# A change to a kernel

A Trainium2 kernel in raw Bass. Each change is traced through the code before it is run; then its result is given, and at the end why.

## The inputs

From the reference program:

~~~python
kernel_name = 'mk_decoder_postln_d1_seqx_r2_e54a83'
~~~

The reference program's inputs, by name, type and shape:

~~~text
x: float32 [2, 2048, 512]
ctx_512: float32 [2, 77, 256]
L0_attn_norm_w: float32 [512]
L0_attn_in_proj_w: float32 [6160, 512]
L0_attn_conv_w: float32 [5120, 4]
L0_attn_conv_b: float32 [5120]
L0_attn_dt_bias: float32 [16]
L0_attn_A_log: float32 [16]
L0_attn_D_skip: float32 [16]
L0_attn_gnorm_w: float32 [1024]
L0_attn_out_proj_w: float32 [512, 1024]
L0_xattn_Wq: float32 [512, 1024]
L0_xattn_Wk: float32 [256, 1024]
L0_xattn_Wv: float32 [256, 1024]
L0_xattn_Wo: float32 [1024, 512]
L0_xattn_bo: float32 [512]
L0_ffn_ln1_g: float32 [512]
L0_ffn_ln1_b: float32 [512]
L0_ffn_w1: float32 [2048, 512]
L0_ffn_b1: float32 [2048]
L0_ffn_ln2_g: float32 [2048]
L0_ffn_ln2_b: float32 [2048]
L0_ffn_w2: float32 [512, 2048]
L0_ffn_b2: float32 [512]
~~~

## The kernel

This version passes the check below. Parts that the changes do not touch are left out, as marked.

~~~python
from contextlib import ExitStack
import numpy as np
import concourse.bass as bass
from concourse import mybir
F32 = mybir.dt.float32
F16 = mybir.dt.float16
BF16 = mybir.dt.bfloat16
ALU = mybir.AluOpType
ACT = mybir.ActivationFunctionType
AX = mybir.AxisListType
P = 128
NC = 4
T = NC * P
DM = 512
KD = DM // P
DI = 1024
KI = DI // P
H = 16
HD = 64
G = 128
PAIRS = H // 2
TILES = 5
FILLS = TILES + 1
# ... lines 24 to 27 left out
WSCALE = 256.0
EPS = 1e-5
FAR = -3e38
SERIES = [1 / 13, 1 / 11, 1 / 9, 1 / 7, 1 / 5, 1 / 3]
def mixer(nc, x_d, norm_d, winT_d, conv_d, convb_d, dtb_d, alog_d, dskip_d, gnorm_d, woutT_d, cum_d, ecum_d, w_d, x1_d, B, NB):
    NBLK = B * NB
    N = NBLK * PAIRS
    ctx = ExitStack()
    with ctx:
# ... lines 37 to 40 left out
        bank = {n: ctx.enter_context(nc.psum_tensor("m_" + n, [P, 512], F32))
                for n in ("pj0", "pj1", "tp0", "tp1", "sc0", "sc1", "psY", "psI")}
        pj = [bank["pj0"], bank["pj1"]]
# ... lines 44 to 51 stand in the diff
        wolo = sb("wolo", [P, KI, DM], F16)
        xs = [sb(f"xs{i}", [P, 2, KD, T], F16) for i in range(2)]
        xin = sb("xin", [P, NC, DM])
        ybuf = sb("ybuf", [P, KI, T])
        yhl = sb("yhl", [P, 2, KI, T], F16)
# ... lines 57 to 71 left out
        cumB = sb("cumB", [P, 2, T])
        dec = sb("dec", [P, 2, T])
# ... lines 74 to 77 left out
        tabs = {n: sb(n, [P, H * NC]) for n in
                ("u", "nu", "nab", "rel", "v", "rc", "s1", "sq", "po", "a", "ws")}
        tabs["d2"] = tabs["nu"]
        both = {n: sb(n, [P, 2, H * NC]) for n in ("dt", "ncum", "w", "dl")}
        cumT = sb("cumT", [H * NC, P])
        ecumT = sb("ecumT", [H * NC, P])
        ident, tri, sfx, ones = (sb(n, [P, P]) for n in ("ident", "tri", "sfx", "ones"))
# ... lines 85 to 87 left out
        nw = sb("nw", [P, KD])
# ... lines 89 to 93 left out
        dsk = sb("dsk", [P, H])
        skip = sb("skip", [P, PAIRS])
        half = sb("half", [P, NC])
        ss, vr, rs, vr2, rs2, vr3, rs3 = (sb(n, [P, NC]) for n in ("ss", "vr", "rs", "vr2", "rs2", "vr3", "rs3"))
        st6 = sb("st6", [P, NC, 6])
        mv = sb("mv", [P, NC, 2])
        S = {n: sem("m_" + n) for n in (
# ... lines 101 to 107 stand in the diff
            if count > 0:
                eng.wait_ge(S[name], count)
        def per_head(t, it):
            at = it % PAIRS * 2 * NC
            return t[:, it // PAIRS % 2, at:at + 2 * NC].rearrange("p (h c) -> p c h", c=NC).unsqueeze(3).broadcast_to([P, NC, 2, HD])
        def chp(t):
            return t[:, :].rearrange("p (c h d) -> p c h d", c=NC, h=2)
        def column(name, it, h, c):
            at = it % PAIRS * 2 * NC + h * NC + c
            return both[name][:, it // PAIRS % 2, at:at + 1]
# ... lines 118 to 126 left out
        def split_matmul(eng, out, ahi, alo, bhi, blo, n):
            for k in range(n):
                eng.matmul(out, ahi(k), bhi(k), start=(k == 0), stop=False)
                eng.matmul(out, ahi(k), blo(k), start=False, stop=False)
                mm = eng.matmul(out, alo(k), bhi(k), start=False, stop=(k == n - 1))
            return mm
        block = ctx.enter_context(nc.Block())
        @block.sync
        def _(sp):
# ... lines 136 to 139 left out
            def stage_in(n):
                after(sp, "lo_cut", (n - 1) * FILLS)
                for t in range(FILLS):
                    col = col_of(n, t)
                    sp.dma_start(stage[n % 2][:, t, :].rearrange("p (k n) -> p k n", k=KD), win[:, :, col:col + P]).then_inc(S[f"staged{n % 2}"], 16)
            def stage_out(s):
                sp.wait_ge(S["lo_cut"], (PAIRS - 1 + s) * FILLS)
                sp.dma_start(stage[s][:, 0:KD, :], wout[:, s]).then_inc(S[f"staged{s}"], 16)
            def keep_weights(n):
                sp.wait_ge(S["lo_cut"], (n + 1) * FILLS)
                sp.dma_start(w_d[n], wp[n % 2][:, :, :, :, :].rearrange("p i s k n -> p (i s k n)")).then_inc(S["w_out"], 16)
            def load_weights(m):
                sp.wait_ge(S["pj_full"], (m - 1) * FILLS)
                if m < PAIRS + 2:
                    sp.wait_ge(S["w_out"], 16 * PAIRS)
                sp.dma_start(wp[m % 2][:, :, :, :, :].rearrange("p i s k n -> p (i s k n)"), w_d[m % PAIRS]).then_inc(S[f"w_in{m % 2}"], 16)
            def load_x(blk):
# ... lines 157 to 163 stand in the diff
            def spread_decay(it):
                after(sp, "yst", it * 2)
                for h in range(2):
                    at = (it % PAIRS * 2 + h) * NC
                    row = ecum_d[it // PAIRS % 2, at:at + NC, :].rearrange("r l -> (r l)")
                    sp.dma_start(ecB[h * HD:(h + 1) * HD, :], row.partition_broadcast(HD)).then_inc(S["ecum_in"], 16)
            def pass_cum(blk):
# ... lines 171 to 179 stand in the diff
            load_x(0)
            sp.dma_start(nw[:, :], norm_d).then_inc(S["const_in"], 16)
            sp.dma_start(stage_dt[:, :, :], win[:, :, DTCOL:NPROJ]).then_inc(S["dt_staged"], 16)
            for dst, src in ((cw[:, :, :], conv_d), (cb[:, :], convb_d), (gw[:, :], gnorm_d),
# ... lines 184 to 225 left out
        def _(pool):
# ... lines 227 to 250 left out
            def state(it):
                after(pool, "yi_full", it)
                after(pool, "h", it * 8)
                if it // PAIRS % NB == 0:
                    pool.memset(hc[:, 0, :], 0.0).then_inc(S["hc0"], 1)
                else:
                    pool.tensor_copy(hc[:, 0, :], hst[:, it % PAIRS, :]).then_inc(S["hc0"], 1)
            def select(it):
                pool.wait_ge(S["cum_in"], it * 16 + 16)
                square = cumB[:, :, :].rearrange("p h (c l) -> p (h c) l", c=NC)
                pool.affine_select(out=square, in_=square, compare_op=ALU.is_ge, fill=FAR, base=0,
                                   pattern=[[0, 2 * NC], [1, P]], channel_multiplier=-1).then_inc(S["masked"], 1)
# ... lines 263 to 275 left out
            def norm_power(blk, c):
                pool.wait_ge(S["ln_v"], blk * NC + c + 1)
                pool.tensor_tensor(rs3[:, c:c + 1], vr3[:, c:c + 1], half[:, 0:1], ALU.pow).then_inc(S["ln_r"], 1)
# ... lines 279 to 283 left out
            for it in range(N):
                blk, j = it // PAIRS, it % PAIRS
                n, more, ends = it + 1, it + 1 < N, j == 0 and blk > 0
                state(it)
                if more:
                    head(n, 0)
                if ends:
                    add_square(it - 1)
# ... lines 292 to 307 stand in the diff
                        head(n, 2)
                    if it:
                        add_square(it - 1)
                if more:
                    tail(n, 2)
                    head(n, 3)
                    tail(n, 3)
# ... lines 315 to 330 stand in the diff
                norm_power(NBLK - 1, c)
        @block.tensor
        def _(pe):
            def project(n, t):
                slot = n % 2
# ... lines 336 to 343 left out
                else:
                    pe.wait_ge(S["evac"], n * TILES + t - 1)
                if n < PAIRS:
# ... lines 347 to 380 stand in the diff
                for c in range(NC):
                    mm = pe.matmul(psI[:, c:c + 1], sqsum[:, c * P:(c + 1) * P], ones[:, 0:1], start=True, stop=True)
                mm.then_inc(S["ss_full"], 1)
# ... lines 384 to 406 stand in the diff
            sums(0)
            for t in range(3, FILLS):
                project(0, t)
            for it in range(N):
                blk, j = it // PAIRS, it % PAIRS
                X = xbc[it % 2]
                more, ends = it + 1 < N, j == 0 and blk > 0
                next_too = blk + 1 < NBLK
                def feat(t, c):
                    return X[:, t * T + c * P:t * T + (c + 1) * P]
                def turn(t, dst, full):
                    for c in range(NC):
                        tr = pe.transpose(dst[:, c * P:(c + 1) * P], feat(t, c), ident[:, :])
# ... lines 420 to 427 stand in the diff
                turn(1, tp[1], "b0T")
                if more:
                    project(it + 1, 0)
# ... lines 431 to 448 stand in the diff
                    mm.then_inc(S["sc_full"], 1)
                pe.wait_ge(S["b_evac"], it * 2 + 2)
                for c in range(NC):
                    for h in range(2):
                        mm = pe.matmul(tp[1][:, c * P + h * HD:c * P + (h + 1) * HD], bn[:, h, c * P:(c + 1) * P],
                                       xw[:, c * P + h * HD:c * P + (h + 1) * HD], start=True, stop=True)
                mm.then_inc(S["s_full"], 1)
                if ends:
                    spread_rstd(blk - 1)
# ... lines 458 to 499 stand in the diff
            spread_rstd(NBLK - 1)
            for c in range(NC):
                output(NBLK - 1, c)
        @block.scalar
        def _(act):
            def cut_high(n, t):
                slot = n % 2
                act.wait_ge(S[f"staged{slot}"], 16 * FILLS * (n // 2 + 1))
                if n >= 2:
                    act.wait_ge(S["pj_full"], (n - 1) * FILLS)
                    act.wait_ge(S["w_out"], (n - 1) * 16)
                act.activation(wp[slot][:, t, 0].rearrange("p k n -> p (k n)"), stage[slot][:, t, :], ACT.Copy, scale=WSCALE).then_inc(S["hi_cut"], 1)
            def cut_out_high(s, k):
                act.wait_ge(S[f"staged{s}"], 16 * FILLS * (PAIRS // 2) + 16)
                act.activation(wohi[:, s * KD + k, :], stage[s][:, k, :], ACT.Copy, scale=gws[:, s * KD + k:s * KD + k + 1]).then_inc(S["hi_cut"], 1)
            def evac(n, t):
                g = n * TILES + t
                act.wait_ge(S["pj_full"], n * FILLS + t + 1)
                slot_free(act, n, t)
                after(act, "tail", g - 1 if t % 2 == 0 and t else (g if t == 0 else g - (2 if t == 1 else 1)))
                ch = tile_of(n, t)
                act.activation(raw[t % 2][:, CONV - 1:CONV - 1 + T], pj[t % 2][:, :], ACT.Copy, scale=1 / WSCALE)
                act.activation(xbc[n % 2][:, t * T:(t + 1) * T], pj[t % 2][:, :], ACT.Identity,
                               scale=cw3[:, ch:ch + 1], bias=cb[:, ch:ch + 1]).then_inc(S["evac"], 1)
            def silu(n, t):
                act.wait_ge(S[f"conv{t % 2}"], conv_step(n, t, CONV - 1))
                act.activation(xbc[n % 2][:, t * T:(t + 1) * T], xbc[n % 2][:, t * T:(t + 1) * T], ACT.Silu).then_inc(S["silu"], 1)
# ... lines 527 to 537 left out
                act.activation(sq[j % 2][:, :] if j else sqsum[:, :], ybuf[:, j, :], ACT.Square).then_inc(S["gsq"], 1)
            def turned_back(it, h):
# ... lines 540 to 552 stand in the diff
                for c in range(NC):
                    after(act, "sumsq", blk * NC + c)
                    act.activation(junk[:, :], xin[:, c, :], ACT.Square, accum_out=ss[:, c:c + 1]).then_inc(S["sumsq"], 1)
# ... lines 556 to 562 stand in the diff
                    act.wait_ge(S["lo_cut"], PAIRS * FILLS + 2 * KD)
                after(act, "o_full", blk * NC - NC + c + 1)
                act.activation(yhi[:, :, c * P:(c + 1) * P], ybuf[:, :, c * P:(c + 1) * P], ACT.Copy).then_inc(S["y_hi"], 1)
            def twice(blk):
                act.wait_ge(S["xr_in"], blk * 16 + 16)
                for c in range(NC):
                    act.activation(xr[:, c, :], xr[:, c, :], ACT.Copy, scale=2.0).then_inc(S["xr_two"], 1)
            def exp_u(blk):
                act.wait_ge(S["dt_chain"], blk * CHAIN + 4)
# ... lines 572 to 582 stand in the diff
            act.wait_ge(S["const_in"], 7 * 16)
            for k in range(KD):
                x_high(0, k)
            for t in range(FILLS):
# ... lines 587 to 602 left out
            for it in range(N):
                blk, j = it // PAIRS, it % PAIRS
                n, more, ends = it + 1, it + 1 < N, j == 0 and blk > 0
                next_too = blk + 1 < NBLK
                cut = it + 2 if it + 2 < PAIRS else None
                gate_silu(it)
                silu(it, 4)
# ... lines 610 to 670 stand in the diff
                y_high(NBLK - 1, c)
        @block.vector
        def _(dve):
            def cut_low(n, t):
                slot = n % 2
                dve.wait_ge(S["hi_cut"], n * FILLS + t + 1)
                dve.scalar_tensor_tensor(out=wp[slot][:, t, 1].rearrange("p k n -> p (k n)"), in0=stage[slot][:, t, :], scalar=WSCALE,
                                         in1=wp[slot][:, t, 0].rearrange("p k n -> p (k n)"), op0=ALU.mult, op1=ALU.subtract).then_inc(S["lo_cut"], 1)
# ... lines 679 to 693 left out
            def convolved(n, t):
                for k in range(CONV - 1):
                    conv(n, t, k)
# ... lines 697 to 699 left out
            def scale_input(blk, c):
                dve.wait_ge(S["rstd"], blk + 1)
                dve.tensor_scalar(xin[:, c, :], xin[:, c, :], rs[:, c:c + 1], None, ALU.mult).then_inc(S["x_scaled"], 1)
# ... lines 703 to 716 stand in the diff
                dve.tensor_scalar(tabs["nu"][:, :], tabs["u"][:, :], -1.0, None, ALU.mult).then_inc(S["dt_chain"], 1)
                dve.tensor_scalar(tabs["rel"][:, :], tabs["u"][:, :], 0.0, None, ALU.max).then_inc(S["dt_chain"], 1)
            def dt_minus_abs(blk):
                behind(blk, 2)
                dve.tensor_tensor(tabs["nab"][:, :], tabs["u"][:, :], tabs["nu"][:, :], ALU.min).then_inc(S["dt_chain"], 1)
# ... lines 722 to 736 left out
            def dt_series(blk, i):
                behind(blk, 9 + i)
                dve.scalar_tensor_tensor(out=tabs["po"][:, :], in0=tabs["po"][:, :], scalar=SERIES[i], in1=tabs["sq"][:, :],
                                         op0=ALU.add, op1=ALU.mult).then_inc(S["dt_chain"], 1)
            def dt_log_half(blk):
                behind(blk, 9 + len(SERIES))
                dve.scalar_tensor_tensor(out=tabs["po"][:, :], in0=tabs["po"][:, :], scalar=1.0, in1=tabs["s1"][:, :],
                                         op0=ALU.add, op1=ALU.mult).then_inc(S["dt_chain"], 1)
            def dt_whole(blk):
                behind(blk, 10 + len(SERIES))
                dve.scalar_tensor_tensor(out=both["dt"][:, blk % 2, :], in0=tabs["po"][:, :], scalar=2.0, in1=tabs["rel"][:, :],
                                         op0=ALU.mult, op1=ALU.add).then_inc(S["dt_chain"], 1)
            def dt_times_a(blk):
                behind(blk, 11 + len(SERIES))
                after(dve, "tab_full", blk)
# ... lines 752 to 761 stand in the diff
                after(dve, "y_full", it)
                after(dve, "w_set", it // PAIRS + 1)
                for dst, by in ((xdt, "dt"), (xw, "w")):
                    dve.tensor_tensor(chp(dst), chp(tp[0]), per_head(both[by], it), ALU.mult).then_inc(S["scaled"], 1)
            def gate(it):
                dve.wait_ge(S["ysum"], it + 1)
# ... lines 768 to 774 stand in the diff
                if c == 0:
# ... lines 776 to 778 left out
                for h in range(2):
                    if c:
                        dve.wait_ge(S["h"], it * 8 + 2 * c + h - 1)
                    dst = hc[:, c + 1, h * HD:(h + 1) * HD] if c < NC - 1 else hst[:, it % PAIRS, h * HD:(h + 1) * HD]
                    dve.scalar_tensor_tensor(out=dst, in0=hc[:, c, h * HD:(h + 1) * HD], scalar=column("dl", it, h, c),
                                             in1=tp[1][:, c * P + h * HD:c * P + (h + 1) * HD], op0=ALU.mult, op1=ALU.add).then_inc(S["h"], 1)
            def inner(it):
                dve.wait_ge(S["y_full"], it + 1)
                after(dve, "ysum", it)
                dve.scalar_tensor_tensor(out=xD[:, :], in0=xbc[it % 2][:, 0:T], scalar=skip[:, it % PAIRS:it % PAIRS + 1], in1=psY[:, :],
                                         op0=ALU.mult, op1=ALU.add).then_inc(S["yst"], 1)
            def carried(it):
                dve.wait_ge(S["yi_full"], it + 1)
                dve.wait_ge(S["ecum_in"], it * 32 + 32)
                dve.tensor_tensor(yi[:, :], psI[:, :], ecB[:, :], ALU.mult).then_inc(S["yst"], 1)
            def gate_var(blk):
                dve.wait_ge(S["ss_full"], blk + 1)
                dve.tensor_scalar(vr2[:, :], psI[:, 0:NC], 1 / DI, EPS, ALU.mult, ALU.add).then_inc(S["gvar"], 1)
# ... lines 797 to 803 stand in the diff
                dve.tensor_tensor(ylo[:, :, part], ybuf[:, :, part], yhi[:, :, part], ALU.subtract).then_inc(S["y_lo"], 1)
            def add_input(blk, c):
# ... lines 806 to 816 left out
            def normalise(blk, c):
                dve.wait_ge(S["ln_r"], blk * NC + c + 1)
                dve.tensor_scalar(xr[:, c, :], xr[:, c, :], mv[:, c, 0:1], rs3[:, c:c + 1], ALU.subtract, ALU.mult).then_inc(S["ln_out"], 1)
# ... lines 820 to 851 left out
            dve.wait_ge(S["skip_set"], 2)
# ... lines 853 to 858 stand in the diff
                cut_low(1, t)
            for it in range(N):
                blk, j = it // PAIRS, it % PAIRS
                n, more, ends = it + 1, it + 1 < N, j == 0 and blk > 0
                last, next_too = j == PAIRS - 1, blk + 1 < NBLK
                cut = it + 2 if it + 2 < PAIRS else None
# ... lines 865 to 917 stand in the diff
                    continue
                if last and next_too:
# ... lines 920 to 969 stand in the diff
            scale_y(b, 0)
            scale_y(b, 1)
            y_low(b, 0)
# ... lines 973 to 982 left out
CHAIN = 9 + len(SERIES) + 3
M_CTX = 77
# ... lines 985 to 987 left out
KF = DF // P
PW = 2 * M_CTX
PER_BANK = 3
# ... lines 991 to 995 left out
def attention_ffn(nc, x1_d, ctxT_d, wq_d, wk_d, wv_d, wo_d, bo_d, g1_d, n1_d, w1T_d, b1_d, g2_d, n2_d, w2T_d, b2_d, out_d, B, NB):
# ... lines 997 to 999 left out
    with ctx:
        def sb(name, shape, dt=F32):
            return ctx.enter_context(nc.sbuf_tensor("a_" + name, shape, dt))
        bank = [ctx.enter_context(nc.psum_tensor(f"a_bank{i}", [P, 512], F32)) for i in range(8)]
# ... lines 1004 to 1010 left out
        KB = sb("KB", [P, B, PAIRS, PW])
        V = sb("V", [P, B, DI])
# ... lines 1013 to 1041 left out
        ident = sb("ident", [P, P])
        ident16 = sb("ident16", [P, P], BF16)
        ones = sb("ones", [P, P])
# ... lines 1045 to 1056 left out
        S = {n: ctx.enter_context(nc.semaphore("a_" + n)) for n in (
            "held rows_in ctx_in kv_in const_set q_in o_in w1_in0 w1_in1 w2_in0 w2_in1 hi_cut lo_cut absum abs_all wstep rounded wdone kfull vfull kput vput kzero "
            "xa_in0 xa_in1 x1b_set x2b_set pw_c pw_d pw_e pw_f g2_mul n2_add "
            "xT xhi xlo q_full q_put sc_full p_sub p_exp p_done pstep ptT ptput pv_full ohi olo wo_full "
            "cst x2_set dst_ hq_set hq_T hqT_put f1_full h1_set gelu est squared h_norm qst h2_set h2_T h2T_put f2_full fst_ out_set stored0 stored1").split()}
        def split_matmul(eng, out, a_hi, a_lo, b_hi, b_lo, n):
            for k in range(n):
                eng.matmul(out, a_hi(k), b_hi(k), start=(k == 0), stop=False)
                eng.matmul(out, a_hi(k), b_lo(k), start=False, stop=False)
                mm = eng.matmul(out, a_lo(k), b_hi(k), start=False, stop=(k == n - 1))
            return mm
# ... lines 1068 to 1532 left out
    ecum_d = nc.dram_tensor("ecums", [2, H * NC, P], F32, kind="Internal").ap()
    w_d = nc.dram_tensor("parts", [PAIRS, P, FILLS * 2 * KD * P], F16, kind="Internal").ap()
# ... lines 1535 to 1538 left out
def kernel(**inputs):
# ... lines 1540 to 1545 left out
    B, L, _ = inputs["x"].shape
# ... lines 1547 to 1568 left out
~~~

## The check

Each version is built for the chip and then run in the instruction-level simulator with its race detector on. The run must end, and the outputs must be finite and agree with the reference within bounds. A version can fail by a data race, a semaphore race, a deadlock, NaN or inf, wrong values, a read of memory that it has not written, or a refusal by the build. The simulator fills memory that was never written with NaN and refuses most reads of bytes that still belong to an earlier tile.

## Change 1, to the kernel above

~~~diff
--- before.py
+++ after.py
@@ -44,8 +44,9 @@
         tp = [bank["tp0"], bank["tp1"]]
         sc = [bank["sc0"], bank["sc1"]]
         psY, psI = bank["psY"], bank["psI"]
-        turned = tp + sc
-        made = [psY, sc[0], sc[1], sc[0]]
+        def turned(blk, k):
+            return sc[k % 2] if blk or k < 2 else tp[k % 2]
+        made = [sc[0], sc[1], psY, sc[0]]
         wp = [sb(f"wp{i}", [P, FILLS, 2, KD, P], F16) for i in range(2)]
         wdt = sb("wdt", [P, 2, KD, H], F16)
         wohi = sb("wohi", [P, KI, DM], F16)
@@ -101,7 +102,7 @@
             "held const_in const_set cw_set skip_set a_set neg_a dt_staged dt_cut_hi dt_cut_lo "
             "staged0 staged1 hi_cut lo_cut w_out w_in0 w_in1 "
             "x_in sumsq var rstd x_scaled xT_tr x_hi x_lo dt_full dt_chain v_exp tab_full tab_read tab_exp w_set "
-            "cum_out cum_in ecum_in h_zero "
+            "cum_out ecum_out cum_in ecum_in h_zero "
             "pj_full evac head tail conv0 conv1 silu z_silu xT b0T b1T b_evac sc_full s_full y_full yi_full exp masked scaled g h hc0 yst ysum "
             "gated gsq squared ss_full gvar grstd rs_full y_scaled y_hi y_lo xr_in xr_two o_full ln_a ln_st ln_ag ln_v ln_r ln_out stored").split()}
         def after(eng, name, count):
@@ -157,7 +158,7 @@
                 after(sp, "xT_tr", blk * KD)
                 sp.dma_start(xin[:, :, :], rows(x_d, blk)).then_inc(S["x_in"], 16)
             def spread_cum(it):
-                after(sp, "exp", it)
+                after(sp, "exp", it * 2)
                 j = it % PAIRS
                 row = cum_d[it // PAIRS % 2, j * 2 * NC:(j + 1) * 2 * NC, :].rearrange("r l -> (r l)")
                 sp.dma_start(cumB[:, :, :].rearrange("p h t -> p (h t)"), row.partition_broadcast(P)).then_inc(S["cum_in"], 16)
@@ -171,9 +172,10 @@
                 sp.wait_ge(S["tab_read"], blk * 2 + 2)
                 sp.dma_start(cum_d[blk % 2], cumT[:, :]).then_inc(S["cum_out"], 16)
                 sp.wait_ge(S["tab_exp"], blk * 3 + 3)
-                sp.dma_start(ecum_d[blk % 2], ecumT[:, :]).then_inc(S["cum_out"], 16)
-                sp.wait_ge(S["cum_out"], blk * 32 + 32)
+                sp.dma_start(ecum_d[blk % 2], ecumT[:, :]).then_inc(S["ecum_out"], 16)
+                sp.wait_ge(S["cum_out"], blk * 16 + 16)
                 spread_cum(blk * PAIRS)
+                sp.wait_ge(S["ecum_out"], blk * 16 + 16)
             def store(blk, c):
                 sp.wait_ge(S["ln_out"], blk * NC + c + 1)
                 sp.dma_start(rows(x1_d, blk)[:, c, :], xr[:, c, :]).then_inc(S["stored"], 16)
@@ -292,16 +294,16 @@
                     if more:
                         tail(n, 0)
                         head(n, 1)
+                    select(it)
                     gate_power(blk - 1)
                     if more:
                         tail(n, 1)
                         head(n, 2)
-                    select(it)
                 else:
                     if more:
                         tail(n, 0)
                         head(n, 1)
-                        if j == PAIRS - 2 and blk + 1 < NBLK:
+                        if j == 3 and blk + 1 < NBLK:
                             input_power(blk + 1)
                         tail(n, 1)
                     if more:
@@ -315,16 +317,12 @@
                     head(n, 4)
                 if j < PAIRS - 1:
                     select(n)
-                if ends:
-                    norm_power(blk - 1, 0)
                 if more:
                     tail(n, 4)
-                if ends:
-                    norm_power(blk - 1, 1)
-                    norm_power(blk - 1, 2)
                 add_y(it)
                 if ends:
-                    norm_power(blk - 1, 3)
+                    for c in range(NC):
+                        norm_power(blk - 1, c)
             add_square(N - 1)
             gate_power(NBLK - 1)
             for c in range(NC):
@@ -347,34 +345,28 @@
                     pe.wait_ge(S["lo_cut"], n * FILLS + t + 1)
                 split_matmul(pe, pj[t % 2][:, :], lambda k: wp[slot][:, t, 0, k, :], lambda k: wp[slot][:, t, 1, k, :],
                              lambda k: x[:, 0, k, :], lambda k: x[:, 1, k, :], KD).then_inc(S["pj_full"], 1)
-            def turn_input(blk):
+            def turn_input(blk, k):
                 pe.wait_ge(S["x_scaled"], blk * NC + NC)
-                after(pe, "h", blk * PAIRS * 8 - 8)
-                after(pe, "g", blk * PAIRS * 2 - 2)
-                after(pe, "b_evac", blk * PAIRS * 2 - 2)
-                for k in range(KD):
-                    for c in range(NC):
-                        tr = pe.transpose(turned[k][:, c * P:(c + 1) * P], xin[:, c, k * P:(k + 1) * P], ident[:, :])
-                    tr.then_inc(S["xT_tr"], 1)
+                for c in range(NC):
+                    tr = pe.transpose(turned(blk, k)[:, c * P:(c + 1) * P], xin[:, c, k * P:(k + 1) * P], ident[:, :])
+                tr.then_inc(S["xT_tr"], 1)
             def dt_product(blk):
                 x = xs[blk % 2]
                 pe.wait_ge(S["x_lo"], blk * KD + KD)
                 if blk == 0:
                     pe.wait_ge(S["dt_cut_lo"], 1)
-                after(pe, "yst", blk * PAIRS * 2 - 2)
                 for c in range(NC):
                     part = slice(c * P, (c + 1) * P)
-                    mm = split_matmul(pe, psY[:, c * H:(c + 1) * H], lambda k: x[:, 0, k, part], lambda k: x[:, 1, k, part],
+                    mm = split_matmul(pe, sc[0][:, c * H:(c + 1) * H], lambda k: x[:, 0, k, part], lambda k: x[:, 1, k, part],
                                       lambda k: wdt[:, 0, k, :], lambda k: wdt[:, 1, k, :], KD)
                 mm.then_inc(S["dt_full"], 1)
             def sums(blk):
                 pe.wait_ge(S["dt_chain"], blk * CHAIN + CHAIN)
-                after(pe, "yst", blk * PAIRS * 2 - 2)
                 n = H * NC
-                pe.matmul(psI[:, 0:n], tri[:, :], tabs["a"][:, :], start=True, stop=True)
-                pe.matmul(psI[:, n:2 * n], sfx[:, :], tabs["a"][:, :], start=True, stop=True)
-                pe.matmul(psI[:, 2 * n:3 * n], ones[:, :], tabs["a"][:, :], start=True, stop=True)
-                pe.matmul(psI[0:n, 256:256 + P], tabs["a"][:, :], tri[:, :], start=True, stop=True).then_inc(S["tab_full"], 1)
+                pe.matmul(sc[0][:, 0:n], tri[:, :], tabs["a"][:, :], start=True, stop=True)
+                pe.matmul(sc[0][:, n:2 * n], sfx[:, :], tabs["a"][:, :], start=True, stop=True)
+                pe.matmul(sc[0][:, 2 * n:3 * n], ones[:, :], tabs["a"][:, :], start=True, stop=True)
+                pe.matmul(sc[0][0:n, 256:256 + P], tabs["a"][:, :], tri[:, :], start=True, stop=True).then_inc(S["tab_full"], 1)
             def sum_squares(blk):
                 pe.wait_ge(S["squared"], (blk + 1) * (PAIRS - 1))
                 pe.wait_ge(S["yst"], (blk + 1) * 2 * PAIRS)
@@ -384,23 +376,22 @@
             def spread_rstd(blk):
                 pe.wait_ge(S["grstd"], blk + 1)
                 for c in range(NC):
-                    mm = pe.matmul(psI[:, c * P:(c + 1) * P], rs2[:, c:c + 1].broadcast_to([P, P]), ident[:, :], start=True, stop=True)
+                    mm = pe.matmul(tp[0][:, c * P:(c + 1) * P], rs2[:, c:c + 1].broadcast_to([P, P]), ident[:, :], start=True, stop=True)
                 mm.then_inc(S["rs_full"], 1)
             def output(blk, c):
                 pe.wait_ge(S["y_lo"], blk * NC + c + 1)
-                if c == 0:
-                    pe.wait_ge(S["yst"], (blk + 1) * PAIRS * 2 - 1)
-                    if blk == 0:
-                        pe.wait_ge(S["lo_cut"], PAIRS * FILLS + 2 * KD)
-                if c == 1:
-                    pe.wait_ge(S["g"], (blk + 1) * PAIRS * 2 + (2 if blk + 1 < NBLK else 0))
+                if c == 0 and blk == 0:
+                    pe.wait_ge(S["lo_cut"], PAIRS * FILLS + 2 * KD)
+                if c == 2:
+                    pe.wait_ge(S["yst"], (blk + 1) * PAIRS * 2 + (1 if blk + 1 < NBLK else -1))
                 if c == 3:
-                    pe.wait_ge(S["ln_a"], blk * NC + 2)
+                    pe.wait_ge(S["ln_a"], blk * NC + 1)
                 part = slice(c * P, (c + 1) * P)
                 split_matmul(pe, made[c][:, :], lambda k: yhi[:, k, part], lambda k: ylo[:, k, part],
                              lambda k: wohi[:, k, :], lambda k: wolo[:, k, :], KI).then_inc(S["o_full"], 1)
             pe.wait_ge(S["const_set"], 8)
-            turn_input(0)
+            for k in range(KD):
+                turn_input(0, k)
             dt_product(0)
             for t in range(3):
                 project(0, t)
@@ -420,8 +411,8 @@
                     tr.then_inc(S[full], 1)
                 pe.wait_ge(S["silu"], it * TILES + 1)
                 after(pe, "b_evac", it * 2)
-                if j == PAIRS - 1 and next_too or it == 0:
-                    pe.wait_ge(S["x_lo"], (it + 1) // PAIRS * KD + KD)
+                if j == 1 and blk:
+                    pe.wait_ge(S["y_scaled"], blk * NC)
                 turn(0, tp[0], "xT")
                 pe.wait_ge(S["silu"], it * TILES + 2)
                 after(pe, "h", it * 8)
@@ -431,18 +422,21 @@
                 pe.wait_ge(S["scaled"], it * 2 + 2)
                 pe.wait_ge(S["silu"], it * TILES + 3)
                 turn(2, tp[0], "b1T")
-                if j == PAIRS - 1 and next_too:
-                    dt_product(blk + 1)
                 if more:
                     project(it + 1, 1)
                 if ends:
                     sum_squares(blk - 1)
                 pe.wait_ge(S["silu"], it * TILES + 5)
                 after(pe, "g", it * 2)
-                if ends:
-                    after(pe, "ln_a", blk * NC - NC)
+                if j == 0:
+                    pe.wait_ge(S["tab_read"], blk * 2 + 2)
+                    pe.wait_ge(S["tab_exp"], blk * 3 + 3)
                 if j == 1 and blk:
                     pe.wait_ge(S["ln_a"], blk * NC)
+                if j in (5, 6) and next_too:
+                    pe.wait_ge(S["x_lo"], (blk + 1) * KD + 2 * (j - 4))
+                if j == 7 and next_too:
+                    pe.wait_ge(S["dt_chain"], (blk + 1) * CHAIN + 1)
                 for h in range(2):
                     for c in range(NC):
                         mm = pe.matmul(sc[h][:, c * P:(c + 1) * P], feat(1 + h, c), feat(3 + h, c), start=True, stop=True)
@@ -458,42 +452,32 @@
                 if more:
                     project(it + 1, 2)
                     project(it + 1, 3)
-                if ends:
-                    output(blk - 1, 0)
-                    output(blk - 1, 1)
-                if j == PAIRS - 1 and next_too:
-                    sums(blk + 1)
                 pe.wait_ge(S["g"], it * 2 + 2)
-                after(pe, "yst", it * 2 - 1)
-                if ends:
-                    pe.wait_ge(S["ln_a"], (blk - 1) * NC + 1)
-                if j == PAIRS - 1 and next_too or it == 0:
-                    pe.wait_ge(S["dt_chain"], (it + 1) // PAIRS * CHAIN + CHAIN)
+                after(pe, "yst", it * 2)
                 for c in range(NC):
                     for h in range(2):
                         mm = pe.matmul(psY[h * HD:(h + 1) * HD, c * P:(c + 1) * P], xdt[:, c * P + h * HD:c * P + (h + 1) * HD],
                                        GM[:, h, c * P:(c + 1) * P], start=True, stop=True)
                 mm.then_inc(S["y_full"], 1)
-                if j == PAIRS - 2 and next_too:
-                    turn_input(blk + 1)
-                if more:
-                    project(it + 1, 4)
-                if ends:
-                    output(blk - 1, 2)
-                    output(blk - 1, 3)
                 pe.wait_ge(S["h"], it * 8 + 6)
                 pe.wait_ge(S["hc0"], it + 1)
-                after(pe, "yst", it * 2)
-                if j == PAIRS - 1 and next_too or it == 0:
-                    pe.wait_ge(S["tab_read"], (it + 1) // PAIRS * 2 + 2)
-                    pe.wait_ge(S["tab_exp"], (it + 1) // PAIRS * 3 + 3)
-                if ends:
-                    pe.wait_ge(S["y_scaled"], blk * NC)
                 for c in range(NC):
                     for h in range(2):
                         mm = pe.matmul(psI[h * HD:(h + 1) * HD, c * P:(c + 1) * P], hc[:, c, h * HD:(h + 1) * HD], feat(3 + h, c),
                                        start=True, stop=True)
                 mm.then_inc(S["yi_full"], 1)
+                if j in (4, 5) and next_too:
+                    turn_input(blk + 1, 2 * (j - 4))
+                    turn_input(blk + 1, 2 * (j - 4) + 1)
+                if j == 6 and next_too:
+                    dt_product(blk + 1)
+                if more:
+                    project(it + 1, 4)
+                if j == 7 and next_too:
+                    sums(blk + 1)
+                if ends:
+                    for c in range(NC):
+                        output(blk - 1, c)
                 if more:
                     project(it + 1, 5)
             sum_squares(NBLK - 1)
@@ -540,13 +524,12 @@
                 act.wait_ge(S["b1T" if h else "b0T"], it + 1)
                 after(act, "s_full", it)
                 act.activation(bn[:, h, :], tp[1 - h][:, :], ACT.Copy).then_inc(S["b_evac"], 1)
-            def decay(it):
+            def decay(it, h):
                 act.wait_ge(S["masked"], it + 1)
                 act.wait_ge(S["tab_read"], it // PAIRS * 2 + 2)
-                after(act, "g", it * 2)
-                for h in range(2):
-                    for c in range(NC):
-                        ins = act.activation(dec[:, h, c * P:(c + 1) * P], cumB[:, h, c * P:(c + 1) * P], ACT.Exp, bias=column("ncum", it, h, c))
+                after(act, "g", it * 2 - 1 + h)
+                for c in range(NC):
+                    ins = act.activation(dec[:, h, c * P:(c + 1) * P], cumB[:, h, c * P:(c + 1) * P], ACT.Exp, bias=column("ncum", it, h, c))
                 ins.then_inc(S["exp"], 1)
             def input_squares(blk):
                 act.wait_ge(S["x_in"], blk * 16 + 16)
@@ -556,7 +539,7 @@
             def x_high(blk, k):
                 after(act, "pj_full", (blk - 1) * PAIRS * FILLS)
                 act.wait_ge(S["xT_tr"], blk * KD + k + 1)
-                act.activation(xs[blk % 2][:, 0, k, :], turned[k][:, :], ACT.Copy, scale=nw[:, k:k + 1]).then_inc(S["x_hi"], 1)
+                act.activation(xs[blk % 2][:, 0, k, :], turned(blk, k)[:, :], ACT.Copy, scale=nw[:, k:k + 1]).then_inc(S["x_hi"], 1)
             def y_high(blk, c):
                 act.wait_ge(S["y_scaled"], blk * NC + c + 1)
                 if blk == 0 and c == 0:
@@ -572,11 +555,11 @@
                 act.activation(tabs["v"][:, :], tabs["nab"][:, :], ACT.Exp).then_inc(S["v_exp"], 1)
             def exp_sums(blk):
                 act.wait_ge(S["tab_full"], blk + 1)
-                after(act, "cum_out", blk * 32)
+                after(act, "ecum_out", blk * 16)
                 after(act, "w_set", blk)
-                act.activation(ecumT[:, :], psI[0:H * NC, 256:256 + P], ACT.Exp).then_inc(S["tab_exp"], 1)
                 for n, dst in enumerate((tabs["ws"][:, :], both["dl"][:, blk % 2, :])):
-                    act.activation(dst, psI[:, (n + 1) * H * NC:(n + 2) * H * NC], ACT.Exp).then_inc(S["tab_exp"], 1)
+                    act.activation(dst, sc[0][:, (n + 1) * H * NC:(n + 2) * H * NC], ACT.Exp).then_inc(S["tab_exp"], 1)
+                act.activation(ecumT[:, :], sc[0][0:H * NC, 256:256 + P], ACT.Exp).then_inc(S["tab_exp"], 1)
             input_squares(0)
             act.wait_ge(S["dt_staged"], 16)
             act.activation(wdt[:, 0], stage_dt[:, :, :], ACT.Copy, scale=WSCALE).then_inc(S["dt_cut_hi"], 1)
@@ -610,61 +593,64 @@
                 turned_back(it, 0)
                 if ends:
                     square(it - 1)
-                elif j < PAIRS - 1:
-                    decay(it)
-                if more:
-                    evac(n, 0)
-                turned_back(it, 1)
-                if more:
-                    evac(n, 1)
-                if ends:
-                    decay(it)
-                elif j == PAIRS - 1:
-                    decay(it)
-                    if next_too:
-                        exp_u(blk + 1)
-                if more:
-                    silu(n, 0)
                 if cut:
                     cut_high(cut, 0)
                     cut_high(cut, 1)
+                if more:
+                    evac(n, 0)
+                turned_back(it, 1)
+                if j == PAIRS - 1 and next_too:
+                    exp_u(blk + 1)
+                if ends:
+                    if more:
+                        evac(n, 1)
+                    decay(it, 0)
+                else:
+                    decay(it, 0)
+                    if more:
+                        evac(n, 1)
+                decay(it, 1)
+                if more:
+                    silu(n, 0)
                 if ends:
                     y_high(blk - 1, 0)
                 elif it:
                     square(it - 1)
+                if cut:
+                    cut_high(cut, 2)
                 if more:
                     evac(n, 2)
+                    silu(n, 1)
+                if cut:
+                    cut_high(cut, 3)
+                    cut_high(cut, 4)
+                if more:
+                    evac(n, 3)
                 if ends:
                     y_high(blk - 1, 1)
                 if more:
-                    silu(n, 1)
-                if cut:
-                    cut_high(cut, 2)
-                    cut_high(cut, 3)
-                if more:
-                    evac(n, 3)
                     silu(n, 2)
                 if cut:
-                    cut_high(cut, 4)
                     cut_high(cut, 5)
                 elif it < PAIRS:
                     for k in range(KD):
                         cut_out_high(it + 2 - PAIRS, k)
                 if ends:
                     y_high(blk - 1, 2)
-                if j == PAIRS - 2 and next_too:
-                    for k in range(KD):
-                        x_high(blk + 1, k)
+                if j in (4, 5) and next_too:
+                    x_high(blk + 1, 2 * (j - 4))
+                    x_high(blk + 1, 2 * (j - 4) + 1)
+                if more:
+                    evac(n, 4)
                 if j == PAIRS - 1 and next_too:
                     exp_sums(blk + 1)
+                if more:
+                    silu(n, 3)
                 if ends:
                     y_high(blk - 1, 3)
-                if more:
-                    evac(n, 4)
-                    silu(n, 3)
-                if j == 4:
+                if j == 3:
                     twice(blk)
-                if j == PAIRS - 3 and next_too:
+                if j == 2 and next_too:
                     input_squares(blk + 1)
             square(N - 1)
             for c in range(NC):
@@ -703,14 +689,14 @@
             def x_low(blk, k):
                 dve.wait_ge(S["x_hi"], blk * KD + k + 1)
                 x = xs[blk % 2]
-                dve.scalar_tensor_tensor(out=x[:, 1, k, :], in0=turned[k][:, :], scalar=nw[:, k:k + 1], in1=x[:, 0, k, :],
+                dve.scalar_tensor_tensor(out=x[:, 1, k, :], in0=turned(blk, k)[:, :], scalar=nw[:, k:k + 1], in1=x[:, 0, k, :],
                                          op0=ALU.mult, op1=ALU.subtract).then_inc(S["x_lo"], 1)
             def behind(blk, at):
                 dve.wait_ge(S["dt_chain"], blk * CHAIN + at)
             def dt_shift(blk):
                 dve.wait_ge(S["dt_full"], blk + 1)
                 dve.scalar_tensor_tensor(out=tabs["u"][:, :].rearrange("p (h c) -> p c h", c=NC),
-                                         in0=psY[:, 0:H * NC].rearrange("p (c h) -> p c h", c=NC), scalar=1 / WSCALE,
+                                         in0=sc[0][:, 0:H * NC].rearrange("p (c h) -> p c h", c=NC), scalar=1 / WSCALE,
                                          in1=dtb[:, :].unsqueeze(1).broadcast_to([P, NC, H]), op0=ALU.mult, op1=ALU.add).then_inc(S["dt_chain"], 1)
             def dt_negated(blk):
                 behind(blk, 1)
@@ -752,10 +738,12 @@
                 dve.tensor_tensor(tabs["a"][:, :].rearrange("p (h c) -> p h c", c=NC), both["dt"][:, blk % 2, :].rearrange("p (h c) -> p h c", c=NC),
                                   A[:, :].unsqueeze(2).broadcast_to([P, H, NC]), ALU.mult).then_inc(S["dt_chain"], 1)
             def read_sums(blk):
-                dve.wait_ge(S["tab_exp"], blk * 3 + 3)
-                after(dve, "cum_out", blk * 32)
-                dve.tensor_scalar(both["ncum"][:, blk % 2, :], psI[:, 0:H * NC], -1.0, None, ALU.mult).then_inc(S["tab_read"], 1)
-                dve.tensor_copy(cumT[:, :], psI[0:H * NC, 256:256 + P]).then_inc(S["tab_read"], 1)
+                dve.wait_ge(S["tab_full"], blk + 1)
+                after(dve, "cum_out", blk * 16)
+                dve.tensor_copy(cumT[:, :], sc[0][0:H * NC, 256:256 + P]).then_inc(S["tab_read"], 1)
+                dve.tensor_scalar(both["ncum"][:, blk % 2, :], sc[0][:, 0:H * NC], -1.0, None, ALU.mult).then_inc(S["tab_read"], 1)
+            def weigh_steps(blk):
+                dve.wait_ge(S["tab_exp"], blk * 3 + 1)
                 dve.tensor_tensor(both["w"][:, blk % 2, :], tabs["ws"][:, :], both["dt"][:, blk % 2, :], ALU.mult).then_inc(S["w_set"], 1)
             def scale_x(it):
                 dve.wait_ge(S["xT"], it + 1)
@@ -768,7 +756,7 @@
                 dve.wait_ge(S["z_silu"], it + 1)
                 dve.tensor_tensor(ybuf[:, it % PAIRS, :], ybuf[:, it % PAIRS, :], zb[it % 2][:, :], ALU.mult).then_inc(S["gated"], 1)
             def weigh(it, h):
-                dve.wait_ge(S["exp"], it + 1)
+                dve.wait_ge(S["exp"], it * 2 + h + 1)
                 dve.wait_ge(S["sc_full"], it * 2 + h + 1)
                 dve.tensor_tensor(GM[:, h, :], sc[h][:, :], dec[:, h, :], ALU.mult).then_inc(S["g"], 1)
             def state(it, c):
@@ -797,7 +785,7 @@
             def scale_y(blk, c):
                 part = ybuf[:, :, c * P:(c + 1) * P]
                 dve.wait_ge(S["rs_full"], blk + 1)
-                dve.tensor_tensor(part, part, psI[:, c * P:(c + 1) * P].unsqueeze(1).broadcast_to([P, KI, P]), ALU.mult).then_inc(S["y_scaled"], 1)
+                dve.tensor_tensor(part, part, tp[0][:, c * P:(c + 1) * P].unsqueeze(1).broadcast_to([P, KI, P]), ALU.mult).then_inc(S["y_scaled"], 1)
             def y_low(blk, c):
                 dve.wait_ge(S["y_hi"], blk * NC + c + 1)
                 part = slice(c * P, (c + 1) * P)
@@ -853,6 +841,7 @@
             convolved(0, 0)
             convolved(0, 1)
             read_sums(0)
+            weigh_steps(0)
             for t in range(2, TILES):
                 convolved(0, t)
             for t in range(FILLS):
@@ -865,53 +854,53 @@
                 scale_x(it)
                 if it:
                     gate(it - 1)
-                if j == PAIRS - 2 and next_too:
+                if j == 3 and next_too:
                     input_var(blk + 1)
+                if j == 4 and next_too:
+                    for c in range(NC):
+                        scale_input(blk + 1, c)
+                if j in (5, 6) and next_too:
+                    x_low(blk + 1, 2 * (j - 5))
+                    x_low(blk + 1, 2 * (j - 5) + 1)
+                if cut:
+                    cut_low(cut, 0)
+                    cut_low(cut, 1)
                 if more:
                     convolved(n, 0)
                 if ends:
                     gate_var(blk - 1)
-                if last and next_too:
-                    dt_shift(blk + 1)
-                    dt_negated(blk + 1)
-                    dt_minus_abs(blk + 1)
-                if more:
-                    conv(n, 1, 0)
-                    conv(n, 1, 1)
-                if j == PAIRS - 2 and next_too:
-                    scale_input(blk + 1, 0)
-                    scale_input(blk + 1, 1)
-                state(it, 0)
-                if more:
-                    conv(n, 1, 2)
-                if ends:
+                    if more:
+                        conv(n, 1, 0)
+                        conv(n, 1, 1)
+                    state(it, 0)
+                    if more:
+                        conv(n, 1, 2)
+                    state(it, 1)
                     scale_y(blk - 1, 0)
-                state(it, 1)
-                if ends:
+                    weigh(it, 0)
+                    state(it, 2)
+                    weigh(it, 1)
+                    state(it, 3)
                     scale_y(blk - 1, 1)
-                    state(it, 2)
-                    y_low(blk - 1, 0)
                     if more:
                         convolved(n, 2)
-                    weigh(it, 0)
-                    weigh(it, 1)
-                    state(it, 3)
-                    y_low(blk - 1, 1)
+                    y_low(blk - 1, 0)
+                    inner(it)
                     scale_y(blk - 1, 2)
                     if more:
                         convolved(n, 3)
-                    add_input(blk - 1, 0)
+                    y_low(blk - 1, 1)
+                    carried(it)
                     scale_y(blk - 1, 3)
                     y_low(blk - 1, 2)
-                    normalise(blk - 1, 0)
-                    inner(it)
-                    y_low(blk - 1, 3)
-                    add_input(blk - 1, 1)
                     if more:
                         convolved(n, 4)
+                    add_input(blk - 1, 0)
+                    y_low(blk - 1, 3)
+                    normalise(blk - 1, 0)
+                    add_input(blk - 1, 1)
+                    add_input(blk - 1, 2)
                     normalise(blk - 1, 1)
-                    add_input(blk - 1, 2)
-                    carried(it)
                     add_input(blk - 1, 3)
                     normalise(blk - 1, 2)
                     normalise(blk - 1, 3)
@@ -920,50 +909,56 @@
                     dt_v_plus_2(blk + 1)
                     dt_inverse(blk + 1)
                     dt_ratio(blk + 1)
+                if cut:
+                    cut_low(cut, 2)
                 weigh(it, 0)
-                state(it, 2)
                 if last and next_too:
                     dt_ratio_squared(blk + 1)
                     dt_series_start(blk + 1)
+                if more:
+                    conv(n, 1, 0)
+                    conv(n, 1, 1)
+                state(it, 0)
+                if more:
+                    conv(n, 1, 2)
+                state(it, 1)
                 weigh(it, 1)
+                state(it, 2)
+                if last and next_too:
+                    for i in range(2):
+                        dt_series(blk + 1, i)
                 state(it, 3)
-                if j == PAIRS - 2 and next_too:
-                    scale_input(blk + 1, 2)
-                    scale_input(blk + 1, 3)
                 if last and next_too:
-                    for i in range(len(SERIES)):
+                    for i in range(2, len(SERIES)):
                         dt_series(blk + 1, i)
                     dt_log_half(blk + 1)
                     dt_whole(blk + 1)
                     dt_times_a(blk + 1)
                 if cut:
-                    cut_low(cut, 0)
-                    cut_low(cut, 1)
-                if more:
-                    conv(n, 2, 0)
-                    conv(n, 2, 1)
+                    cut_low(cut, 3)
+                if more:
+                    convolved(n, 2)
                 inner(it)
-                if more:
-                    conv(n, 2, 2)
-                if last and next_too:
-                    read_sums(blk + 1)
-                if cut:
-                    cut_low(cut, 2)
-                    cut_low(cut, 3)
-                if more:
-                    convolved(n, 3)
                 if cut:
                     cut_low(cut, 4)
+                if more:
+                    convolved(n, 3)
+                carried(it)
+                if cut:
                     cut_low(cut, 5)
                 elif it < PAIRS:
                     for k in range(KD):
                         cut_out_low(it + 2 - PAIRS, k)
-                if j == PAIRS - 2 and next_too:
-                    for k in range(KD):
-                        x_low(blk + 1, k)
-                carried(it)
+                if j == 6 and next_too:
+                    dt_shift(blk + 1)
+                    dt_negated(blk + 1)
+                    dt_minus_abs(blk + 1)
+                if last and next_too:
+                    read_sums(blk + 1)
                 if more:
                     convolved(n, 4)
+                if last and next_too:
+                    weigh_steps(blk + 1)
             gate(N - 1)
             b = NBLK - 1
             gate_var(b)
~~~

### Trace

1. The hunks, in order.
- `turned` becomes a function: sc0/sc1, or tp0/tp1 for block 0 with k ≥ 2. `made` becomes [sc0, sc1, psY, sc0].
- Semaphore `ecum_out` is new and takes half of `cum_out`.
- `spread_cum` waits for `exp` at `it * 2`. `pass_cum` waits for the two stores separately.
- Pool: `select` precedes `gate_power`, `input_power` moves to j == 3, and every `norm_power` follows `add_y`.
- PE: `turn_input` is split per k, `dt_product` and `sums` move to sc0, `spread_rstd` moves to tp0, and `output` moves to the end.
- ACT: `decay` is split per h, `exp_sums` is reordered, and `cut_high`, `x_high`, `twice` and `input_squares` move.
- DVE: `read_sums` no longer waits for `tab_exp`, `weigh_steps` is new, `scale_y` reads tp0, and the loop is reordered.

2. Next-block input on sc0/sc1, with blk=0.
- At it=4 PE has waited `g` ≥ 10 before y. It then transposes k=0 into sc0 and k=1 into sc1. ACT `x_high` reads them at it=4, and DVE `x_low` at it=5 after `x_hi`.
- The score matmuls of it=5 wait `x_lo` ≥ 4+2. k=2,3 follow at it=5, and it=6 waits `x_lo` ≥ 8.
- `dt_product(1)` then writes sc0, `dt_shift` reads it, and it=7 waits `dt_chain` ≥ CHAIN+1.
- Each overwrite is ordered after its reader.

3. Startup.
- The four transposes use sc0, sc1, tp0 and tp1. `dt_product(0)` waits `x_lo` ≥ 4, so the removed wait before the first `turn(0, tp[0], ...)` is covered on PE.
- `sums(0)` waits the full chain, past `dt_shift`. The first score matmul waits `tab_read` ≥ 2 and `tab_exp` ≥ 3. Nothing is exposed there.

4. Outputs, at it=8.
- c=0 and c=1 follow `g` ≥ 18. c=2 on psY waits `yst` ≥ 17, which is `inner(8)`. c=3 on sc0 waits `ln_a` ≥ 1.
- it=9 waits `ln_a` ≥ 4 before sc0, sc1 and psY are reused.
- At the last block the bound is 16·NBLK−1, which is `inner(N-1)`. The counts agree.

5. tp0 and psI.
- `spread_rstd` writes tp0 after `b_evac` ≥ 18, so `turned_back(8, 1)` has finished. `turn(0)` at it=9 waits `y_scaled` ≥ 4.
- psI is overwritten after `yst` ≥ 2·it, the carried read. The read by `gate_var` is behind `grstd`, through pool. Both are held.

6. `decay` and its semaphores.
- `weigh(it-1, h)` raises `g` to 2·it−1+h, exactly the count waited for.
- `exp` grows by two per iteration, and `spread_cum(it)` waits 2·it, so both halves are done before cumB is replaced. `weigh` waits 2·it+h+1. Correct.

7. Tables. Does `state` read `both["dl"]` too soon, since `weigh_steps` waits only `tab_exp` ≥ 3·blk+1?
- dl is the second increment. The PE wait for 3·blk+3 stands before the scores, and `state` consumes the tp1 product issued after them. The wait inside `state` is left out, but a read of tp1 must follow `s_full`. That gives an indirect order.
- cumT and ecumT are guarded by `cum_out` and `ecum_out`. `pass_cum` waits `tab_read` +2 and `tab_exp` +3.

8. Do two engines meet on sc0 after `sums`?
- `exp_sums` waits `tab_full` and reads sc0 on ACT. `read_sums` waits `tab_full` and reads sc0 on DVE.
- The old line `dve.wait_ge(S["tab_exp"], blk * 3 + 3)` separated them. It is now in `weigh_steps`, after the reads, and with a smaller count.
- Both read bank sc0, partitions 0-127 and 0-63. The Trainium skill's page "PSUM — Partial Sum Buffer" says two different engines on one bank and quadrant collide, reads against reads included. Nothing orders this pair, at startup or at j=7. This is a bank conflict on the chip if the reads overlap in time. It counts here if the race detector covers reads against reads.

9. ybuf across the block boundary. What keeps `add_y(8)` off rows still being normalised?
- `gate` multiplies `ybuf[:, it % PAIRS, :]` in place after `ysum`, so `add_y(8)` evidently writes `ybuf[:, 0, :]`, from xD and yi.
- `scale_y(0, c)` and the y splits cover all eight rows of ybuf, row 0 included.
- In the old DVE order `carried(8)` followed `y_low(0, 3)`, and `y_low` waits `y_hi`. So `yst` ≥ 18 implied that all old-block uses of ybuf had ended.
- In the new order `carried(8)` precedes `scale_y(blk - 1, 3)`, `y_low(blk - 1, 2)` and `y_low(blk - 1, 3)`. `yst` ≥ 18 no longer covers them, nor `y_high` of c=2 and c=3.
- Pool now runs `add_y(8)` before all `norm_power` calls, so none of their waits delays it. Unless its left-out body waits `y_lo` or an equivalent, its write to row 0 is unordered with `scale_y(blk - 1, 3)`, `y_low(blk - 1, 2)`, `y_low(blk - 1, 3)` and `y_high` of c=3.
- The body is not shown. A wait on `y_lo` ≥ 4 would not deadlock, since `y_low(0, 3)` precedes `normalise(0, 0)`. The place stays open, leaning towards a race.

10. Could ACT and DVE block each other?
- DVE `cut_low(cut, 2)` stands before `weigh(it, 0)`. ACT reaches `cut_high(cut, 2)` through both decays, which need `g` only up to 2·it, then `silu(n, 0)`, whose convolution is already issued, and `square(it-1)`. No cycle.
- At it=8, `y_high(0)` needs `scale_y(0)`, which is issued before `weigh(8, 0)`. `inner(8)` needs y, which follows `project(9, 3)`. Its evacuations precede it on ACT. The order progresses.
- At j=7, `exp_u` needs `dt_chain` +4, issued at j=6. `exp_sums` precedes `silu(n, 3)`, and PE reaches `sums` after `project(n, 4)`, which needs `evac(n, 2)`. This also closes.

11. Sync placement.
- `cut_high(cut, 0)` now precedes `decay(it)` on ACT, and `input_squares(blk + 1)` runs at j=2. If the sync loop placed `stage_in(it + 2)` or `keep_weights(it)` behind `spread_cum(it + 1)`, which waits for that decay, there would be a cycle.
- The sync loop is left out, so no finding rests on it.

12. Weighing.
- Bank reuse and counters hold. Two orderings have disappeared: the ACT/DVE separation on sc0, visible and met first at startup, and the cover that `carried` gave ybuf at the block boundary.
- The first depends on how strictly the detector treats two readers. The second depends on a left-out wait. Both lead to an unordered access rather than a hang or NaN.
- A pass remains quite possible, but the forecast leans to a race.

Verdict before the run: it fails with a data race (chance of passing: 45 in 100).

### Result

The version failed with a data race.

~~~text
PsumBankConflict: PSUM bank conflict (core 0): DVE READ(m_sc0) and the earlier Activation READ(m_sc0) both use PSUM bank 4, partitions 0-31, and nothing orders them: the earlier instruction is Activation instruction #27 and engine DVE is only synchronized with Activation instructions through #21.
Prior Instruction I-13939 : ACT Activation out=[dt.float32@m_ecumT_set:[[128, 64], [1, 128]]] in=[dt.float32@m_sc0_set+256:[[512, 64], [1, 128]], 0, 1, 0] func=ActivationFunctionType.Exp  update:S[m_tab_exp]++1
Current Instruction I-18416 : DVE TensorCopy wait:S[m_tab_full]>=1 out=[dt.float32@m_cumT_set:[[128, 64], [1, 128]]] in=[dt.float32@m_sc0_set+256:[[512, 64], [1, 128]]]  update:S[m_tab_read]++1
~~~

## Trying a fix

Step 8 found this: the earlier Activation #27 is the `ecumT` Exp in `exp_sums(0)`, the DVE READ is the `cumT` copy in `read_sums(0)`, and DVE knows Activation only through #21. Making ACT wait for `tab_read` orders both pairs and keeps `cumT` early.

~~~diff
--- before.py
+++ after.py
@@ -555,5 +555,5 @@
                 act.activation(tabs["v"][:, :], tabs["nab"][:, :], ACT.Exp).then_inc(S["v_exp"], 1)
             def exp_sums(blk):
-                act.wait_ge(S["tab_full"], blk + 1)
+                act.wait_ge(S["tab_read"], blk * 2 + 2)
                 after(act, "ecum_out", blk * 16)
                 after(act, "w_set", blk)
~~~

Two increments per block make `blk * 2 + 2` cover both DVE reads, and those already wait `tab_full`. At startup DVE reached its read without any ACT instruction past #21, so no cycle shows there; at j == 7 the evacuations and `cut_out_high` precede `exp_sums`. The larger risk is step 9: `add_y(8)` may touch `ybuf` before `y_low(0, 3)`, unless a left-out line waits. That keeps the odds moderate. Chance of passing: 62 in 100.

The patched version passed the check.

The run confirms that waiting on `tab_read` orders the ACT reads of `sc[0]` behind both DVE reads without a deadlock in this check; it was not run on a chip. This cures the conflict by fixing the order: ACT now also waits for the DVE work that stands before `read_sums`. The `cumT` copy still goes first. Restoring the DVE wait on `tab_exp` would also order the pair, but would put that copy behind the three ACT reads.

## Why change 1 failed

Two engines on one PSUM bank and quadrant need an order, or separate banks or quadrants, even when both only read. The rule is the checker's, and the Trainium skill's "PSUM — Partial Sum Buffer" states it too.

Before the change one bank, psI, also held these results. `dve.wait_ge(S["tab_exp"], blk * 3 + 3)` kept DVE back until all three ACT reads were done.

If the reads overlap in time, a chip raises `PSUM_COLLISION` (status 1004) and may return wrong data (not run).

The trace in hindsight. Step 8 decided it, with the right bank, engines and removed wait. The result settles its doubt whether the detector covers reads against reads: it does.

Step 3 is false in "Nothing is exposed there": the reported pair belongs to block 0, where both readers start on `tab_full` ≥ 1. Step 8 corrects this without saying so.

Step 9 rested on the left-out body of `add_y`. The patched version leaves that DVE and Pool order alone and ran clean, which suggests that an order in left-out lines covers row 0; the printed lines do not show it. Step 11 rested on the left-out sync loop and made no finding. Step 7 used the unseen wait inside `state`.

To carry over. When a wait is moved below PSUM reads so that two engines start on one producer's increment, check whether their operands share a bank and quadrant. Two accesses there, two reads included, need an order, or separate banks or quadrants.
